# A change to a kernel

A Trainium2 kernel in raw Bass. Each change is traced through the code before it is run; then its result is given, and at the end why.

## The inputs

From the reference program:

~~~python
kernel_name = 'mk_decoder_preln_d1_seqx_r4_1e4f9d'
~~~

The reference program's inputs, by name, type and shape:

~~~text
x: float32 [2, 512, 1024]
ctx_4096: float32 [2, 1024, 1024]
L0_attn_q_codes: int32 [1024, 4096]
L0_attn_q_scales: float32 [8, 4096]
L0_attn_k_codes: int32 [1024, 1024]
L0_attn_k_scales: float32 [8, 1024]
L0_attn_v_codes: int32 [1024, 1024]
L0_attn_v_scales: float32 [8, 1024]
L0_attn_o_codes: int32 [4096, 1024]
L0_attn_o_scales: float32 [32, 1024]
L0_xattn_x1_scale: float32 [1]
L0_xattn_x1_zp: float32 [1]
L0_xattn_x2_scale: float32 [1]
L0_xattn_x2_zp: float32 [1]
L0_ffn_weight: float32 [1024, 1024]
~~~

## The kernel

This version passes the check below. Parts that the changes do not touch are left out, as marked.

~~~python
from contextlib import ExitStack
import numpy as np
import concourse.bass as bass
from concourse import mybir
ALU = mybir.AluOpType
ACT = mybir.ActivationFunctionType
AX_X = mybir.AxisListType.X
F32 = mybir.dt.float32
F16 = mybir.dt.float16
BF16 = mybir.dt.bfloat16
I32 = mybir.dt.int32
P = 128
B, S, D = 2, 512, 1024
NH, NKV, HD, GS = 32, 8, 128, 128
RF = NH // NKV
TT = B * S // P
TB = S // P
KB = D // P
CTX = 1024
NB = D // S
# ... lines 21 to 29 left out
H_UP = 2.0 ** 10
W_UP = 2.0 ** 12
# ... lines 32 to 37 left out
CHUNK = 8 * PIECE
KV_STREAM = 4 * 8
# ... lines 40 to 47 left out
V_TILES = 2 * TT
K_RING = 4
K_BY_ACT = 2
K_BY_DVE = KB - K_BY_ACT
K_ALONE = 2
V_ALONE = 4
V_STAGES = 8
PAIRS = ([("V", i) for i in range(V_ALONE, V_TILES - 1)] + [("Q", b) for b in range(B)] + [("V", V_TILES - 1)])
Q_PAIR = PAIRS.index(("Q", 0))
K_PLACE = [0, 4, 1, 5, 2, 6, 3, 7]
V_CUT_AT = {x: (8 + 2 * x, 9 + 2 * x) for x in range(4)}
Q_CUT_AT = {x: x - 8 for x in range(8, 8 + FIRST_PIECES)}
ABS_FROM = 3
ABS_AT = {x: (2 * (x - ABS_FROM), 2 * (x - ABS_FROM) + 1) for x in range(ABS_FROM, ABS_FROM + KB)}
TABLE_AT = 6
CB = D // P
UNITS = CB // B
O_LAG = 3
# ... lines 66 to 71 stand in the diff
WF_FROM = (NKV - WF_PAIRS + 1) * SLOTS
def wf_late(p):
    if p < KB:
        return p
    return p - WF_FROM + KB - 1 if p > WF_FROM else None
def wf_early(p):
    if p < KB:
        return p + 1 if p + 1 < KB else None
    return p - WF_FROM + KB if p >= WF_FROM else None
def wf_loads(p):
    if p == 0:
        return [1, 2]
    if p < KB:
        return [p + 2]
    u = p - WF_FROM + KB + 1
    return [u] if p > WF_FROM and u < WF_UNITS else []
TWO_FROM = N_UNITS - CB
# ... lines 89 to 118 left out
def build(nc, x_in, ctx_in, codes, scales, q_scales, q_scalars, ffn_w, rope_cos, rope_sin, ident_in, mask_in, out):
    with ExitStack() as ctx:
# ... lines 121 to 124 left out
        def sem(name):
            return ctx.enter_context(nc.semaphore(name))
        x_acc = sb("x_acc", [P, TT, D], F32)
        hT = sb("hT", [P, 2, KB, TT * P], F16)
        k_sb = sb("k_sb", [P, NKV, 2, B * S], F16)
        v_sb = sb("v_sb", [P, NKV, 2, TT, HD], F16)
        w_a = sb("w_a", [P, 2, CHUNK], F16)
        w_b = sb("w_b", [P, 2, CHUNK], F16)
        work = sb("work", [P, 4, D], F32)
# ... lines 134 to 167 left out
        o_codes = w_b[:, 0, 0:CHUNK // 2].rearrange("p (h n) -> p h n", h=RING)
        wf_words = w_b[:, 0, CHUNK // 2:CHUNK].bitcast(F32)
        wf_halves = w_b[:, 0, CHUNK - 2 * WF_W:CHUNK].rearrange("p (l n) -> p l n", l=2)
        prob16 = w_b[:, 1, 0:2 * TURN_W].rearrange("p (l n) -> p l n", l=2)
        i1 = w_b[:, 1, 0:2 * D].bitcast(BF16).rearrange("p (r n) -> p r n", r=2)
        scale_rows, abs_in = x_acc[:, 5, 0:PIECE], [x_acc[:, 4, r * S:(r + 1) * S] for r in range(2)]
        k_rows = ctx_raw[0:KV_STREAM, :]
        v_weights = [w_b, x_acc[:, 0:4, :].rearrange("p r n -> p (r n)").bitcast(F16).rearrange(
            "p (l n) -> p l n", l=2)]
        i2_place = [k_sb[:, :, :, :].bitcast(BF16),
                    v_sb[:, :, :, :, :].rearrange("p h l t d -> p h l (t d)").bitcast(BF16)]
        xs = words(hT[:, :, :, :], "p l k t -> p (l k t)", TT)
        xn = [prob[:, 0:D], work[:, 0, :]]
        cc = words(w_a[:, :, :], "p l n -> p (l n)", 4)[:, 0:4:2, :]
        i1_T = probT[:, :, :, :].rearrange("p l k t -> p (l k t)")[:, 0:2 * D].bitcast(BF16).rearrange(
            "p (r k t) -> p r k t", r=2, k=KB)
# ... lines 184 to 189 stand in the diff
            return k_sb[:, NKV // 2 + r // 2, r % 2, :].bitcast(I32)
        def v_scaled_in(m):
            r = m % V_STAGES
            return v_flat[:, NKV // 2 + r // 2, r % 2 * B * S:(r % 2 + 1) * B * S].bitcast(F32)
        def v_piece(m, l):
            return v_weights[m // 8][:, l, m % 8 * PIECE:(m % 8 + 1) * PIECE]
        def k_codes(head, kb, n=P):
            at = K_PLACE[head] % 4 * KB * P + kb * P
            return w_a[:, K_PLACE[head] // 4, at:at + n]
        def k_sum_of(m, j):
            return prob[:, j * S:(j + 1) * S] if m % 2 == 0 else x_acc[:, 6, j * S:(j + 1) * S]
        def k_part(m, l):
            return k_sb[:, m % NKV, l, m // NKV * S:(m // NKV + 1) * S]
        late_swap, late_rot = (x_acc[:, 7, j * S:(j + 1) * S] for j in range(2))
        def k_scale_of(m, kb):
            n = 2 * (m % NKV) + kb // 4
            return k_scale[:, kb % 4, n:n + 1]
        def v_part(i, l):
            return v_sb[:, i // TT * RF:(i // TT + 1) * RF, l, i % TT, :]
        def bw_pair(q, l):
            if q == 0:
                return w_a[:, l, CHUNK // 2:CHUNK].rearrange("p (j n) -> p j n", j=2)
            return (k_sb[:, :, :, :], v_sb[:, :, :, :, :].rearrange("p h j t d -> p h j (t d)"))[l][
                :, NKV - WF_PAIRS - 1 + q, :, :]
# ... lines 214 to 224 left out
        proj_ps, out_ps, score_ps, side_ps = psum("proj_ps"), psum("out_ps"), psum("score_ps"), psum("side_ps")
        o_banks = [proj_ps, out_ps]
# ... lines 227 to 239 left out
        x_landed = [sem(f"x_landed{t}") for t in range(TT)]
# ... lines 241 to 315 left out
        xs_landed = [sem(f"xs_landed{t}") for t in range(TT)]
# ... lines 317 to 327 left out
        wf_diff = sem("wf_diff")
        wf_added = sem("wf_added")
        wf_hi = sem("wf_hi")
        wf_split = sem("wf_split")
        wf_turned = sem("wf_turned")
        x1_normed = sem("x1_normed")
        x1_scaled = sem("x1_scaled")
        x1_shifted = sem("x1_shifted")
        x1_clipped = sem("x1_clipped")
        x1_rounded = sem("x1_rounded")
        i1_ready = sem("i1_ready")
        i1_turned = sem("i1_turned")
        i1T_ready = sem("i1T_ready")
        xat_done = sem("xat_done")
        x2_ready = sem("x2_ready")
        h3_ready = sem("h3_ready")
# ... lines 344 to 349 stand in the diff
        x_rows = x_in.rearrange("b (t p) d -> (b t) p d", p=P)
        out_rows = out.rearrange("b (t p) d -> (b t) p d", p=P)
        ctx_rows = ctx_in.rearrange("b (k p) d -> (b k) p d", p=P)
        wf_rows = ffn_w.rearrange("(k p) d -> k p d", p=P)
        def q_region(i):
            return w_a, i // B % RING * KB * P + i % B * PIECE
        def prob_runs(part):
            for a, b in TURN_RUNS[part]:
                w = sum(qb + 1 for qb in range(a, b)) * P
                yield SCORE_AT[a], a * TURN_STEP * P, w
        def unit_of(i, k):
            h, b = divmod(i, B)
            return h + b, (0 if b else UNITS) + k
        def score_bank(i, u):
            return (3 * i + u) % 2
        def known(n):
# ... lines 366 to 378 left out
        def _(sp):
            def load_piece(n, r):
                sp.dma_start(stage_c[:, r, :], codes[bass.ds(n, 1), :, :].rearrange("a p n -> (a p) n"))\
                    .then_inc(stage_landed[r], 16)
                sp.dma_start(stage_s[:, r, :],
                             scales[bass.ds(n, 1), :].broadcast_to([P, PIECE])).then_inc(stage_landed[r], 16)
            def load_o(n, r):
                sp.dma_start(stage_o[:, r, :], codes[bass.ds(n, 1), :, :].rearrange("a p n -> (a p) n"))\
                    .then_inc(o_landed[r], 16)
            def load_x(t):
                sp.dma_start(x_acc[:, t, :], x_rows[t]).then_inc(x_landed[t], 16)
            def load_k(m):
                if m >= 2:
                    sp.wait_ge(k_cut, m - 1)
                sp.dma_start(stage_c[:, m % 2, :], codes[m]).then_inc(k_landed[m % 2], 16)
            def load_v(m):
                n = 2 * NKV + m
                if m >= V_STAGES:
                    sp.wait_ge(v_cut, m - V_STAGES + 1)
                sp.dma_start(v_codes_in(m), codes[n]).then_inc(v_landed[m % V_STAGES], 16)
                sp.dma_start(v_scaled_in(m), scales[n:n + 1, :].broadcast_to([P, PIECE]))\
# ... lines 400 to 402 left out
            sp.dma_start(k_rows, scales[0:KV_STREAM, :]).then_inc(k_rows_landed, 16)
# ... lines 404 to 428 left out
            sp.dma_start(scale_rows, scales[SCALE_ROW:SCALE_ROW + P, :]).then_inc(scale_rows_landed, 16)
            sp.wait_ge(k_cut, 2 * NKV)
            for n in range(FIRST_PIECES):
                if n >= 2:
                    sp.wait_ge(piece_done, n - 1)
                load_piece(KV_STREAM + n, n % 2)
            sp.wait_ge(piece_done, FIRST_PIECES - 1)
            load_piece(q_index(0, 0), 0)
            def next_pieces(g, i):
                p = g * SLOTS + i
                after = (g, i + 1) if i + 1 < SLOTS else (g + 1, 0)
                if not (known(p) and FIRST_PIECES + p + 1 >= N_CUT):
                    sp.wait_ge(piece_done, p + FIRST_PIECES)
                    load_piece(q_index(*after), (i + 1) % 2)
                if not (known(p) and p + 1 >= N_SLOTS):
                    if not (known(p) and p == 0):
                        sp.wait_ge(q_ready, p + 1)
                        sp.wait_ge(o_codes_done, p)
                    load_o(o_index(*after), (i + 1) % 2)
            def turn(p):
                for l, done in ((0, prob_hi), (1, prob_lo)):
                    for part, (qa, qz) in enumerate(TURN_PARTS):
                        sp.wait_ge(v_done, V_TILES)
                        if l == 0 and part == 0 and not (known(p) and p == 0):
                            sp.wait_ge(pv_done, p)
                        sp.wait_ge(done[part], p + 1)
                        a, z = qa * TURN_STEP, qz * TURN_STEP + qz + 1
                        sp.dma_start_transpose(probT[:, l, a:z, :], prob16[:, l, a * P:z * P])\
                            .then_inc(prob_turned, 16)
            def load_wf(u):
                q, t = divmod(u, KB)
                if u >= 3:
                    sp.wait_ge(wf_added, u - 1)
                sp.dma_start(wf_place(u)[0], wf_rows[t][:, q * WF_W:(q + 1) * WF_W]).then_inc(wf_landed[u % 2], 16)
            def turn_wf(u):
                q, t = divmod(u, KB)
                for l, done in ((0, wf_hi), (1, wf_split)):
                    sp.wait_ge(done, u + 1)
                    sp.dma_start_transpose(bw_pair(q, l)[:, :, t * P:(t + 1) * P], wf_halves[:, l, :])\
                        .then_inc(wf_turned, 16)
            def load_xs(t):
                sp.dma_start(xs[:, t, :], x_rows[t]).then_inc(xs_landed[t], 16)
            def body(g, with_ctx=False):
                for i in range(SLOTS):
                    p = g * SLOTS + i
                    next_pieces(g, i)
                    if known(p):
                        if p == 0:
                            sp.wait_ge(v_done, V_TILES)
                            sp.wait_ge(k_done, KB * K_TILES)
                        for u in wf_loads(p):
                            load_wf(u)
                        if wf_late(p) is not None:
                            turn_wf(wf_late(p))
                    if known(p) and p == N_SLOTS - 1:
                        sp.wait_ge(q_done, N_SLOTS)
                        load_xs(0)
                        load_xs(1)
                    turn(p)
            each_group(sp, body)
# ... lines 489 to 497 stand in the diff
            def three_products(o, stat, mov, first, last):
                pe.matmul(o, stat(0), mov(0), start=first, stop=False)
                pe.matmul(o, stat(0), mov(1), start=False, stop=False)
                return pe.matmul(o, stat(1), mov(0), start=False, stop=last)
            def k_group(m, kb):
                n, head, b = m * KB + kb, m % NKV, m // NKV
                if kb == 0:
                    pe.wait_ge(h_ready, 2 * TB * (b + 1))
                if n == 0:
                    pe.wait_ge(k_scale_ready, 1)
                if kb % 4 == 0:
                    pe.wait_ge(k_cut, 2 * head + kb // 4 + 1)
                if n >= K_RING:
                    of, at = divmod(n - K_RING, KB)
                    if at < K_BY_ACT:
                        pe.wait_ge(k_first, of * K_BY_ACT + at + 1)
                    else:
                        pe.wait_ge(k_rest, of * K_BY_DVE + at - K_BY_ACT + 1)
                for l in range(2):
                    mm = pe.matmul(k_bank(n), k_codes(head, kb), hT[:, l, kb, b * S:(b + 1) * S],
                                   start=l == 0, stop=l == 1)
                mm.then_inc(k_done, 1)
            def v_group(i, kb):
                c, j = divmod(i, TT)
# ... lines 522 to 526 left out
                mm = three_products(proj_ps[:, i % 2, :], lambda l: hT[:, l, kb, j * P:(j + 1) * P],
                                    lambda l: v_weights[c][:, l, kb * PIECE:(kb + 1) * PIECE], kb == 0, kb == KB - 1)
                if kb == KB - 1:
                    mm.then_inc(v_done, 1)
            def turn_h(t):
# ... lines 532 to 534 left out
                for u in range(2):
                    for k in range(4):
                        mm = pe.transpose(h_bank(t)[:, u, k * P:(k + 1) * P],
                                          hn[:, t % 4, (4 * u + k) * P:(4 * u + k + 1) * P], ident[:, :])
                    mm.then_inc(h_turned, 1)
            def turn_k_rows():
                pe.wait_ge(k_rows_landed, 16)
                for c in range(KB // 2):
                    mm = pe.transpose(out_ps[:, 0, c * KV_STREAM:(c + 1) * KV_STREAM], k_rows[:, c * P:(c + 1) * P],
                                      ident[0:KV_STREAM, 0:KV_STREAM])
                mm.then_inc(k_rows_turned, 1)
            def turn_scales():
                pe.wait_ge(scale_rows_landed, 16)
                pe.wait_ge(h_ready, 2 * TT)
                for c in range(UNITS):
                    mm = pe.transpose(pv_ps[:, c * P:(c + 1) * P], scale_rows[:, c * P:(c + 1) * P], ident[:, :])
                mm.then_inc(scale_rows_turned, 1)
            def q_part(g, i, kbs):
                h, b = divmod(i, B)
                p = g * SLOTS + i
                if kbs[0] == 0:
                    pe.wait_ge(piece_done, g * SLOTS + (2 * h + 2))
                    if known(p) and p == 0:
                        pe.wait_ge(h_ready, 2 * TT)
                    elif known(p) and p == 1:
                        pe.wait_ge(o_table_ready, 1)
                    elif known(p) and p <= FIRST_PIECES:
# ... lines 562 to 564 left out
                for kb in kbs:
                    mm = three_products(q_bank(p), lambda l: w_a[:, l, (h % RING * KB + kb) * P:(h % RING * KB + kb + 1) * P],
                                        lambda l: hT[:, l, kb, b * S:(b + 1) * S], kb == 0, kb == KB - 1)
                if kbs[-1] == KB - 1:
                    mm.then_inc(q_done, 1)
# ... lines 570 to 584 left out
            turn_h(TT - 1)
# ... lines 586 to 594 left out
            def scores(p, i, g, u):
# ... lines 596 to 606 left out
                for qb, off in SCORE_UNITS[u]:
# ... lines 608 to 613 left out
                    mm = pe.matmul(o, q[1], k[0], start=False, stop=True)
                mm.then_inc(s_done[u], 1)
            def weigh(p, i, g):
# ... lines 617 to 623 left out
                for kb, l, m in order + [(0, 1, 0)]:
                    at = kb + kb * TURN_STEP
                    mm = pe.matmul(pv_ps[:, kb * P:S],
# ... lines 627 to 629 left out
                mm.then_inc(pv_done, 1)
            def o_unit(p, i, k):
# ... lines 632 to 641 left out
                for b in range(B):
                    for l in range(2):
                        mm = pe.matmul(o[:, b, :], o_codes[:, h % RING, cb * P:(cb + 1) * P],
                                       ao[:, h % 2, l, b * S:(b + 1) * S], start=l == 0, stop=l == 1)
                mm.then_inc(o_done, 1)
# ... lines 647 to 686 left out
            def two_units(b, k):
# ... lines 688 to 696 left out
                for x in range(2):
                    for l in range(2):
                        mm = pe.matmul(o_banks[n % 2][:, x, :],
                                       o_codes[:, (NH - 1) % RING, (2 * k + x) * P:(2 * k + x + 1) * P],
                                       ao[:, (NH - 1) % 2, l, b * S:(b + 1) * S], start=l == 0, stop=l == 1)
                mm.then_inc(o_done, 1)
            def column_sums(b, h):
# ... lines 704 to 708 left out
                for k in range(KB):
                    mm = pe.matmul(col_ps(b, h), ones_b[:, :], i2_tile(b * KB + k)[:, h * S:(h + 1) * S],
                                   start=(k == 0), stop=(k == KB - 1))
                mm.then_inc(col_summed, 1)
            def turn_y(t):
                pe.wait_ge(o_added, N_UNITS - UNITS if t < TB else N_UNITS - len(LATE_UNITS))
                if t >= TB:
                    pe.wait_ge(o_joined, len(LATE_UNITS))
                if t >= 2:
                    pe.wait_ge(*((x1_first, 1) if t == 2 else (y_copied, t - 2)))
                for c in range(CB):
                    mm = pe.transpose(o_banks[t % 2][:, c // UNITS, c % UNITS * P:(c % UNITS + 1) * P],
                                      x_acc[:, c, t * P:(t + 1) * P], ident[:, :])
                mm.then_inc(y_turned, 1)
            def turn_i1(t):
                pe.wait_ge(i1_ready, t + 1)
                if t == 0:
                    pe.wait_ge(cc_ready, B * NB)
                if t >= 1:
                    pe.wait_ge(i1T_ready, t)
                i1_ps = q_ps.bitcast(BF16)
                for k in range(KB):
                    mm = pe.transpose(i1_ps[:, k * P:(k + 1) * P], i1[:, t % 2, k * P:(k + 1) * P], ident_b[:, :])
# ... lines 732 to 738 stand in the diff
                    for k in range(KB):
                        mm = pe.matmul(score_ps[:, h, :], i1_T[:, t % 2, k, :],
                                       i2_tile(b * KB + k)[:, h * S:(h + 1) * S],
                                       start=(k == 0), stop=(k == KB - 1))
                    mm.then_inc(xat_done, 1)
            def turn_h3(t):
                pe.wait_ge(h3_ready, t + 1)
                for u in range(2):
                    if t == 0:
                        pe.wait_ge(y_copied, TT - 1)
                    else:
                        pe.wait_ge(h3_split, 2 * t - 1 + u)
                    for k in range(4):
                        mm = pe.transpose(out_ps[:, u, k * P:(k + 1) * P],
                                          h3[t % 2][:, (4 * u + k) * P:(4 * u + k + 1) * P], ident[:, :])
                    mm.then_inc(h3_turned, 1)
            def dense(t):
                if t == 0:
                    pe.wait_ge(wf_turned, 2 * 16 * WF_UNITS)
# ... lines 758 to 763 stand in the diff
                        mm = three_products(proj_ps[:, h, :], lambda l: h3_T[:, t % 2, l, k, :],
                                            lambda l: bw_pair(k // 2, l)[:, k % 2, h * S:(h + 1) * S], k == 0, k == KB - 1)
                        if t == 0 and k == 3:
                            turn_i1(h + 1)
# ... lines 768 to 775 stand in the diff
            each_group(pe, body)
            column_sums(0, 1)
            o_unit(N_SLOTS, 0, 2)
            column_sums(1, 0)
            o_unit(N_SLOTS, 0, 3)
            for k in range(UNITS):
                two_units(0, k)
            for t in range(TB):
                turn_y(t)
            weigh(N_SLOTS - 1, SLOTS - 1, NKV - 1)
            column_sums(1, 1)
            two_units(1, 0)
            two_units(1, 1)
            turn_i1(0)
            two_units(1, 2)
            cross(0, (0,))
            two_units(1, 3)
            cross(0, (1,))
# ... lines 794 to 800 stand in the diff
        @block.scalar
        def _(act):
            act.dma_start(ident[:, :], ident_in).then_inc(const_landed, 16)
            act.dma_start(swapped[:, 0:P], mask_in).then_inc(const_landed, 16)
            n_root = [0]
            def next_roots(k, c0=0):
                n_root[0] += 1
                act.wait_ge(var_ready, n_root[0])
                act.activation(root[:, 1, c0:c0 + k], root[:, 0, c0:c0 + k], ACT.Sqrt).then_inc(root_ready, 1)
            def piece(n, r, region, up, free):
                w, col = region
                act.wait_ge(piece_scaled, n + 1)
                act.wait_ge(*free)
                act.activation(w[:, 0, col:col + PIECE], stage_s[:, r, :], ACT.Copy, scale=up)\
                    .then_inc(piece_hi, 1)
            def swap(src, done):
                act.activation(swapped[0:64, :], src[64:128, :], ACT.Copy)
                act.activation(swapped[64:128, :], src[0:64, :], ACT.Copy).then_inc(done, 1)
            def h_part(t):
                for u in range(2):
                    act.wait_ge(h_turned, 2 * t + u + 1)
                    act.activation(hT[:, 0, 4 * u:4 * u + 4, t * P:(t + 1) * P],
                                   h_bank(t)[:, u, :].rearrange("p (k t) -> p k t", k=4), ACT.Copy, scale=H_UP)\
                        .then_inc(h_hi, 1)
            def v_scales(m):
                act.wait_ge(v_landed[m % V_STAGES], 32 * (m // V_STAGES + 1))
                act.activation(v_scaled_in(m), v_scaled_in(m), ACT.Copy, scale=W_UP).then_inc(v_up, 1)
            def v_upper(m):
                act.wait_ge(v_scaled, m + 1)
                act.activation(v_piece(m, 0), v_scaled_in(m), ACT.Copy).then_inc(v_hi, 1)
            def k_evict(m, kb):
# ... lines 832 to 834 left out
                act.activation(k_sum_of(m, kb), k_bank(m * KB + kb), ACT.Copy, scale=k_scale_of(m, kb))\
# ... lines 836 to 843 left out
            def late_swaps():
                act.wait_ge(k_joined, K_TILES)
                y = k_sum_of(K_TILES - 1, 0)
                act.activation(late_swap[0:64, :], y[64:128, :], ACT.Copy)
                act.activation(late_swap[64:128, :], y[0:64, :], ACT.Copy).then_inc(k_swapped, 1)
            def late_upper():
                act.wait_ge(k_summed, K_TILES)
                act.activation(k_part(K_TILES - 1, 0), late_rot, ACT.Copy).then_inc(k_hi, 1)
            def k_upper(m):
# ... lines 853 to 855 left out
                act.activation(k_part(m, 0), rot[:, :], ACT.Copy).then_inc(k_hi, 1)
            def v_evict(i):
                act.wait_ge(v_done, i + 1)
                act.activation(v_part(i, 0), proj_ps[:, i % 2, :].rearrange("p (h d) -> p h d", h=RF), ACT.Copy,
                               scale=1.0 / (H_UP * W_UP)).then_inc(v_hi_done, 1)
# ... lines 861 to 867 left out
            def q_hi(p):
# ... lines 869 to 871 left out
                act.activation(q_sb[:, 0, :], rot[:, :], ACT.Copy).then_inc(q_hi_done, 1)
            def exps(p, i, u):
# ... lines 874 to 876 left out
                for qb, off in SCORE_UNITS[u]:
                    w, c = (qb + 1) * P, SCORE_COL[qb]
                    ins = act.activation(prob[:, SCORE_AT[qb]:SCORE_AT[qb] + w],
                                         score_ps[:, score_bank(i, u), off:off + w], ACT.Exp,
                                         bias=neg_max[:, c:c + 1], scale=-1.0, accum_out=row_sum[:, c:c + 1])
                ins.then_inc(exp_done, 1)
            def o_cut(p, i):
# ... lines 884 to 889 left out
                act.activation(o_codes[:, h % RING, b * PIECE:(b + 1) * PIECE], stage_o[:, i % 2, :], ACT.Copy,
# ... lines 891 to 894 left out
            def prob_split(p, part):
# ... lines 896 to 898 left out
                for at, to, w in prob_runs(part):
                    ins = act.activation(prob16[:, 0, to:to + w], prob[:, at:at + w], ACT.Copy)
                ins.then_inc(prob_hi[part], 1)
            def ao_part(p, i):
# ... lines 903 to 906 left out
                act.activation(ao[:, h % 2, 0, b * S:(b + 1) * S], pv_ps, ACT.Copy, scale=O_UP / P_UP)\
# ... lines 908 to 911 left out
            def abs_part(a):
                t, h = divmod(a, 2)
                act.wait_ge(abs_landed[h], 16 * t + 16)
                act.activation(abs_in[h], abs_in[h], ACT.Abs, scale=1.0 / D,
# ... lines 916 to 925 left out
            def wf_upper(u):
# ... lines 927 to 929 left out
                act.activation(wf_halves[:, 0, :], wf_place(u)[1], ACT.Copy, scale=F_UP).then_inc(wf_hi, 1)
            def slot(g, i, with_ctx=False):
# ... lines 932 to 951 left out
                if with_ctx:
                    act.wait_ge(ctx_landed, q * 16 + 16)
                    act.activation(ctx_raw[:, :], ctx_raw[:, :], ACT.Identity, scale=scal[:, 5:6],
# ... lines 955 to 961 left out
                if with_ctx:
                    act.wait_ge(ctx_clipped, q + 1)
                    act.activation(ctx_raw[:, :], ctx_raw[:, :], ACT.Copy, bias=ROUND).then_inc(ctx_rounded, 1)
# ... lines 965 to 976 left out
                if with_ctx:
                    act.wait_ge(ctx_rounded, q + 1)
                    act.activation(dst, ctx_raw[:, :], ACT.Copy, bias=-(ROUND + Q_MID)).then_inc(ctx_free, 1)
# ... lines 980 to 1064 left out
            def column_part(b, h):
                act.wait_ge(col_summed, b * NB + h + 1)
                act.activation(cc[:, b, h * S:(h + 1) * S], col_ps(b, h), ACT.Identity, scale=scal[:, 6:7],
                               bias=scal[:, 10:11]).then_inc(cc_ready, 1)
            def y_copy(t):
                act.wait_ge(y_turned, t + 1)
                act.activation(x1_rows(t), o_banks[t % 2][:, :, :].rearrange("p h (k t) -> p (h k) t", t=P), ACT.Copy)\
                    .then_inc(y_copied, 1)
            def x1_round(t):
                act.wait_ge(x1_clipped, t - 1)
                act.activation(xn[t % 2], xn[t % 2], ACT.Copy, bias=ROUND).then_inc(x1_rounded, 1)
            def x1_scale(t):
                act.wait_ge(x1_normed, t + 1)
                act.activation(xn[t % 2], xn[t % 2], ACT.Identity, scale=scal[:, 4:5],
                               bias=scal[:, 1:2]).then_inc(x1_scaled, 1)
            def x1_sum(t):
                if t < 2:
                    act.wait_ge(x1_shifted, t + 1)
                else:
# ... lines 1084 to 1090 stand in the diff
            def o_scale(k):
                n = TWO_FROM + UNITS + k
                act.wait_ge(o_done, n + 1)
                for x in range(2):
                    cb = 2 * k + x
                    ins = act.activation(late_unit(k)[:, x, :], o_banks[n % 2][:, x, :], ACT.Copy,
                                         scale=o_now[:, (NH - 1) % 2, cb:cb + 1])
                ins.then_inc(o_scaled, 1)
            def i1_T_part(t):
                act.wait_ge(i1_turned, t + 1)
                if t == 0:
                    act.wait_ge(pv_done, N_SLOTS)
                act.activation(i1_T[:, t % 2, :, :].rearrange("p k t -> p (k t)"),
                               q_ps.bitcast(BF16), ACT.Copy).then_inc(i1T_ready, 1)
            def h3_part(t):
                for u in range(2):
                    act.wait_ge(h3_turned, 2 * t + u + 1)
# ... lines 1108 to 1113 stand in the diff
            column_part(0, 1)
            column_part(1, 0)
            y_copy(1)
            next_roots(1)
            y_copy(2)
            y_copy(3)
            ao_part(N_SLOTS - 1, SLOTS - 1)
            x1_scale(0)
            column_part(1, 1)
            x1_sum(0)
            i1_T_part(0)
            for u in LATE_UNITS:
                o_scale(u)
            y_copy(4)
            y_copy(5)
            next_roots(3)
            y_copy(6)
# ... lines 1131 to 1140 stand in the diff
                if more:
                    x1_scale(t + 2)
                if t == 0:
                    x1_sum(1)
# ... lines 1145 to 1151 stand in the diff
        @block.gpsimd
        def _(pool):
            def sine(swap_done, n, done):
                pool.wait_ge(swap_done, n + 1)
                pool.tensor_tensor(swapped[:, :], swapped[:, :], sin_t[:, :], ALU.mult).then_inc(done, 1)
            def norm(qb):
                at, w, col = SCORE_AT[qb], (qb + 1) * P, SCORE_COL[qb]
                return pool.tensor_scalar(prob[:, at:at + w], prob[:, at:at + w], row_inv[:, col:col + 1], P_UP,
                                          ALU.mult, ALU.mult)
            def prob_rest(p, part):
                pool.wait_ge(prob_hi[part], p + 1)
                for at, to, w in prob_runs(part):
                    ins = pool.tensor_tensor(prob16[:, 1, to:to + w], prob[:, at:at + w], prob16[:, 0, to:to + w],
                                             ALU.subtract)
                ins.then_inc(prob_lo[part], 1)
            def q_lo(p):
                pool.wait_ge(q_hi_done, p + 1)
                pool.tensor_tensor(q_sb[:, 1, :], rot[:, :], q_sb[:, 0, :], ALU.subtract).then_inc(q_ready, 1)
            def k_convert(m):
                pool.wait_ge(k_landed[m % 2], 16 * (m // 2 + 1))
                pool.tensor_scalar(k_codes(m // 2, m % 2 * 4, PIECE), stage_c[:, m % 2, :], -CODE_ZERO, 1.0,
                                   ALU.add, ALU.mult).then_inc(k_cut, 1)
            def v_lower(m):
                pool.wait_ge(v_hi, m + 1)
                pool.tensor_tensor(v_piece(m, 1), v_scaled_in(m), v_piece(m, 0), ALU.subtract).then_inc(v_cut, 1)
# ... lines 1177 to 1179 left out
            def k_lower(m):
                pool.wait_ge(k_hi, m + 1)
                pool.tensor_tensor(k_part(m, 1), rot[:, :], k_part(m, 0), ALU.subtract).then_inc(k_ready, 1)
# ... lines 1183 to 1219 left out
            def wf_clip(u):
                raw, _ = wf_place(u)
# ... lines 1222 to 1279 left out
            for t in range(4, TT):
                x1_add(t)
                x1_clip(t - 1)
            x1_clip(TT - 1)
        @block.vector
        def _(dve):
# ... lines 1286 to 1295 left out
            def row_roots(k, last, c0=0, between=lambda: None):
# ... lines 1297 to 1306 left out
                then_own(dve.tensor_tensor(root[:, 3, cs], root[:, 2, cs], root[:, 0, cs], ALU.mult))
                then_own(dve.tensor_tensor(root[:, 3, cs], root[:, 3, cs], root[:, 2, cs], ALU.mult))
                then_own(dve.tensor_scalar(root[:, 3, cs], root[:, 3, cs], -0.5, 1.5, ALU.mult, ALU.add))
                then_own(dve.tensor_tensor(root[:, 3, cs], root[:, 3, cs], root[:, 2, cs], ALU.mult))
            def normalise(dst, src, c):
                return dve.tensor_scalar(dst, src, mean_var[:, c, 0:1], root[:, 3, c:c + 1], ALU.subtract, ALU.mult)
            def piece_scale(n, r):
                dve.wait_ge(stage_landed[r], (n - r) * 16 + 32)
                dve.scalar_tensor_tensor(stage_s[:, r, :], stage_c[:, r, :], -CODE_ZERO, stage_s[:, r, :],
                                         ALU.add, ALU.mult).then_inc(piece_scaled, 1)
            def piece_lo(n, r, region, up):
                w, col = region
                dve.wait_ge(piece_hi, n + 1)
                dve.scalar_tensor_tensor(w[:, 1, col:col + PIECE], stage_s[:, r, :], up, w[:, 0, col:col + PIECE],
                                         ALU.mult, ALU.subtract).then_inc(piece_done, 1)
            def v_scale(m):
                dve.wait_ge(v_up, m + 1)
                dve.scalar_tensor_tensor(v_scaled_in(m), v_codes_in(m), -CODE_ZERO, v_scaled_in(m),
                                         ALU.add, ALU.mult).then_inc(v_scaled, 1)
            def k_add(m, *kbs):
                for kb in kbs:
# ... lines 1328 to 1333 left out
                    dve.scalar_tensor_tensor(y, k_bank(m * KB + kb), k_scale_of(m, kb), y, ALU.mult, ALU.add)\
                        .then_inc(k_rest, 1)
            def k_cos(m):
# ... lines 1337 to 1343 left out
                dve.tensor_tensor(rot[:, :], k_sum_of(m, 0), cos_t[:, :], ALU.mult).then_inc(k_cosed, 1)
# ... lines 1345 to 1348 left out
            def late_join():
# ... lines 1350 to 1353 left out
                dve.tensor_tensor(late_rot, k_sum_of(m, 0), cos_t[:, :], ALU.mult).then_inc(k_cosed, 1)
            def late_sum():
                dve.wait_ge(k_swapped, K_TILES)
                dve.tensor_tensor(late_swap, late_swap, sin_t[:, :], ALU.mult).then_inc(k_sined, 1)
# ... lines 1358 to 1360 left out
            def late_lower():
                m = K_TILES - 1
                dve.wait_ge(k_hi, K_TILES)
                dve.tensor_tensor(k_part(m, 1), late_rot, k_part(m, 0), ALU.subtract).then_inc(k_ready, 1)
            def v_rest(i):
                dve.wait_ge(v_hi_done, i + 1)
                dve.scalar_tensor_tensor(v_part(i, 1), proj_ps[:, i % 2, :].rearrange("p (h d) -> p h d", h=RF),
                                         1.0 / (H_UP * W_UP), v_part(i, 0), ALU.mult, ALU.subtract).then_inc(v_ready, 1)
# ... lines 1369 to 1376 left out
            def h_split(t, us=range(2)):
                for u in us:
                    dve.wait_ge(h_hi, 2 * t + u + 1)
                    dve.scalar_tensor_tensor(hT[:, 1, 4 * u:4 * u + 4, t * P:(t + 1) * P],
                                             h_bank(t)[:, u, :].rearrange("p (k t) -> p k t", k=4), H_UP,
                                             hT[:, 0, 4 * u:4 * u + 4, t * P:(t + 1) * P],
                                             ALU.mult, ALU.subtract).then_inc(h_ready, 1)
            def k_scales():
                dve.wait_ge(k_rows_turned, 1)
                turned = out_ps[:, 0, 0:KB // 2 * KV_STREAM].rearrange("p (c r) -> p c r", r=KV_STREAM)
                dve.tensor_scalar(k_scale[:, :, :], turned[:, :, 0:2 * NKV], K_UP, None, ALU.mult)\
# ... lines 1388 to 1440 left out
            dve.tensor_scalar(scal[:, 6:7], scal[:, 1:2], -1.0, Q_MID, ALU.mult, ALU.add)
            dve.tensor_scalar(scal[:, 7:8], scal[:, 3:4], -1.0, Q_MID, ALU.mult, ALU.add)
            dve.tensor_scalar(scal[:, 8:9], scal[:, 3:4], -float(CTX), Q_MID * CTX, ALU.mult, ALU.add)
            dve.tensor_tensor(scal[:, 9:10], scal[:, 0:1], scal[:, 2:3], ALU.mult)
            then_own(dve.tensor_scalar(scal[:, 10:11], scal[:, 3:4], -float(CTX), Q_MID * CTX, ALU.mult, ALU.add))
            dve.tensor_tensor(scal[:, 10:11], scal[:, 10:11], scal[:, 6:7], ALU.mult).then_inc(ctx_free, 1)
            dve.memset(ones_b[:, :], 1.0).then_inc(scal_ready, 1)
            def q_cos(p):
                dve.wait_ge(q_swapped, p + 1)
                dve.tensor_tensor(q_bank(p), q_bank(p), cos_t[:, :], ALU.mult).then_inc(q_cosed, 1)
# ... lines 1451 to 1458 left out
            def scale_table():
                dve.wait_ge(scale_rows_turned, 1)
                turned = pv_ps.rearrange("p (c r) -> p r c", c=UNITS)
                for s0, row, step, n in O_ROWS:
                    ins = dve.tensor_scalar(o_table[:, s0:s0 + n, :], turned[:, row:row + (n - 1) * step + 1:step, :],
                                            1.0 / O_UP, None, ALU.mult)
                ins.then_inc(o_table_ready, 1)
                dve.wait_ge(o_table_ready, 1)
            def wf_difference(u):
# ... lines 1468 to 1471 left out
                dve.scalar_tensor_tensor(diff, diff, wf_mean[:, 0, u % KB:u % KB + 1], raw, ALU.mult, ALU.subtract)\
                    .then_inc(wf_diff, 1)
            def wf_lower(u):
                dve.wait_ge(wf_hi, u + 1)
                dve.scalar_tensor_tensor(wf_halves[:, 1, :], wf_place(u)[1], F_UP, wf_halves[:, 0, :],
                                         ALU.mult, ALU.subtract).then_inc(wf_split, 1)
# ... lines 1478 to 1532 left out
            def o_add(p, i, k):
# ... lines 1534 to 1538 left out
                if known(p) and p < O_LAG + B:
                    ins = dve.tensor_scalar(y, u, s, None, ALU.mult)
                else:
                    ins = dve.scalar_tensor_tensor(y, u, s, y, ALU.mult, ALU.add)
                ins.then_inc(o_added, 1)
            def add_two(b, k):
                dve.wait_ge(o_done, TWO_FROM + b * UNITS + k + 1)
                u = o_banks[k % 2]
                for x in range(2):
                    y, cb = x_acc[:, 2 * k + x, b * S:(b + 1) * S], 2 * k + x
                    ins = dve.scalar_tensor_tensor(y, u[:, x, :], o_now[:, (NH - 1) % 2, cb:cb + 1], y, ALU.mult, ALU.add)
                ins.then_inc(o_added, 1)
            def ao_rest(p, i):
                h, b = divmod(i, B)
                dve.wait_ge(ao_hi, p + 1)
                dve.scalar_tensor_tensor(ao[:, h % 2, 1, b * S:(b + 1) * S], pv_ps, O_UP / P_UP,
                                         ao[:, h % 2, 0, b * S:(b + 1) * S], ALU.mult, ALU.subtract)\
# ... lines 1556 to 1640 left out
            def x1_quant(t):
                dve.wait_ge(x1_scaled, t + 1)
                then_own(dve.tensor_scalar(xn[t % 2], xn[t % 2], 0.0, ROUND, ALU.max, ALU.add))
                dve.tensor_scalar(xn[t % 2], xn[t % 2], ROUND + QMAX, ROUND + Q_MID,
                                  ALU.min, ALU.subtract).then_inc(x1_shifted, 1)
            def x2_part(t, between=lambda: None):
                b = t // TB
                dve.wait_ge(i1_ready, t + 1)
                then_own(dve.tensor_tensor(sums[:, 6:7], sums[:, 4 + t % 2:5 + t % 2], scal[:, 7:8], ALU.mult))
                for h in range(NB):
                    dve.wait_ge(xat_done, 2 * t + h + 1)
                    y = (rot, swapped)[h][:, :]
                    if h:
                        between()
                    dve.scalar_tensor_tensor(y, score_ps[:, h, :], sums[:, 6:7], cc[:, b, h * S:(h + 1) * S],
                                             ALU.add, ALU.add).then_inc(x2_ready, 1)
                dve.wait_ge(x2_ready, 2 * t + 2)
                for h in range(NB):
                    x1 = x1_rows(t, h)
                    ins = dve.scalar_tensor_tensor(x1, by_block((rot, swapped)[h][:, :]), scal[:, 9:10], x1,
                                                   ALU.mult, ALU.add)
                then_own(ins)
            def h3_norm(t):
                normalise(by_block(h3[t % 2]), x1_rows(t), 0).then_inc(h3_ready, 1)
            def h3_lo(t):
                for u in range(2):
                    dve.wait_ge(h3_hi, 2 * t + u + 1)
                    dve.scalar_tensor_tensor(h3_T[:, t % 2, 1, 4 * u:4 * u + 4, :],
# ... lines 1669 to 1674 stand in the diff
                dve.scalar_tensor_tensor(x2, by_block(proj_ps[:, h, :]), 1.0 / (H_UP * F_UP), x2, ALU.mult, ALU.add)\
                    .then_inc(y_ready, 1)
            each_group(dve, body)
            for k in range(UNITS):
                add_two(0, k)
            x1_part()
            wf_lower(WF_UNITS - 1)
            row_roots(1, x1_stats(0, 0))
            dve.wait_ge(prob_lo[1], N_SLOTS)
            x1_norm(0, 0)
            ao_rest(N_SLOTS - 1, SLOTS - 1)
            x1_quant(0)
            add_two(1, 0)
            add_two(1, 1)
            x1_stats(1, 1)
            dve.wait_ge(cc_ready, B * NB)
# ... lines 1691 to 1693 left out
            for t in range(TT):
                more = t + 2 < TT
                if t:
                    x2_part(t)
                    last = row_stats(0, t)
                if more and t:
                    last = x1_stats(1, t + 2)
                if t:
                    row_roots(2 if more else 1, last)
                    h3_norm(t)
                if t == 0:
                    x1_norm(1, 1)
                    h3_lo(t)
                    x1_norm(2, 2)
                    x1_quant(1)
                elif more:
# ... lines 1710 to 1717 stand in the diff
def _pairs_apart(w):
    r, n = w.shape
    return w.reshape(r, n // HD, HD // 2, 2).transpose(0, 1, 3, 2).reshape(r, n)
def _stream(q, k, v, o, rows):
    q, k = _pairs_apart(q), _pairs_apart(k)
    def heads(w, h, half):
        t = w[:, h * HD:(h + 1) * HD].reshape(KB, rows, HD)[half * 4:half * 4 + 4]
        return t.transpose(1, 0, 2).reshape(rows, PIECE)
    pieces = []
    for c in range(2):
        pieces += [heads(k, c * RF + h, half) for h in range(RF) for half in range(2)]
    for c in range(2):
        pieces += [v.reshape(KB, rows, NKV * HD)[kb][:, c * PIECE:(c + 1) * PIECE] for kb in range(KB)]
    pieces += [heads(q, h, half) for h in range(RF) for half in range(2)]
    o = o.reshape(NH, rows, D)
    for g in range(NKV):
        for i in range(SLOTS):
            for _, (kind, a, b) in slot_pieces(i, g == 0, g == NKV - 1):
# ... lines 1736 to 1740 left out
def _rope_tables():
# ... lines 1742 to 1744 left out
    undo = np.float32(1.0 / (H_UP * W_UP))
# ... lines 1746 to 1748 left out
def kernel(**inputs):
# ... lines 1750 to 1774 left out
    out = nc.dram_tensor("out_0_dram", (B, S, D), F32, kind="ExternalOutput").ap()
# ... lines 1776 to 1778 left out
~~~

## The check

Each version is built for the chip and then run in the instruction-level simulator with its race detector on. The run must end, and the outputs must be finite and agree with the reference within bounds. A version can fail by a data race, a semaphore race, a deadlock, NaN or inf, wrong values, a read of memory that it has not written, or a refusal by the build. The simulator fills memory that was never written with NaN and refuses most reads of bytes that still belong to an earlier tile.

## Change 1, to the kernel above

~~~diff
--- before.py
+++ after.py
@@ -66,6 +66,8 @@
 O_BACK = UNITS * O_LAG
 N_UNITS = NH * CB
 RING = 2
+H3_BY_PE = 2
+I1_BY_PE = 3
 WF_PAIRS = KB // 2
 WF_UNITS = WF_PAIRS * KB
 WF_W = 2 * P
@@ -184,6 +186,7 @@
         h3 = [stage_c[:, :, :].bitcast(F32).rearrange("p r n -> p (r n)"),
               stage_s[:, :, :].rearrange("p r n -> p (r n)")]
         h3_T = w_b[:, 0, :].rearrange("p (r l k t) -> p r l k t", r=2, l=2, k=KB)
+        h3_halves = w_b[:, 1, 2 * D:4 * D].rearrange("p (l n) -> p l n", l=2)
         v_flat = v_sb[:, :, :, :, :].rearrange("p h j t d -> p h (j t d)")
         def v_codes_in(m):
             r = m % V_STAGES
@@ -344,6 +347,11 @@
         h3_turned = sem("h3_turned")
         h3_hi = sem("h3_hi")
         h3_split = sem("h3_split")
+        h3_upper = sem("h3_upper")
+        h3_lower = sem("h3_lower")
+        h3_up_turned = [[sem(f"h3_up_turned{r}_{u}") for u in range(2)] for r in range(2)]
+        h3_low_turned = [sem(f"h3_low_turned{r}") for r in range(2)]
+        i1_by_dma = [sem(f"i1_by_dma{r}") for r in range(2)]
         ffn_done = sem("ffn_done")
         y_ready = sem("y_ready")
         out_stored = sem("out_stored")
@@ -489,9 +497,29 @@
             turn_wf(WF_UNITS - 1)
             for t in range(2, TT):
                 load_xs(t)
-            for t in range(TT):
+            def store(t):
                 sp.wait_ge(y_ready, 2 * t + 2)
                 sp.dma_start(out_rows[t].rearrange("p (k t) -> p k t", t=P), x1_rows(t)).then_inc(out_stored, 16)
+            def i1_by_queue(t):
+                sp.wait_ge(xat_done, 2 * (t - 2) + 2)
+                sp.wait_ge(i1_ready, t + 1)
+                sp.dma_start_transpose(i1_T[:, t % 2, :, :], i1[:, t % 2, :]).then_inc(i1_by_dma[t % 2], 16)
+            def h3_by_queue(t):
+                sp.wait_ge(ffn_done, 2 * (t - 2) + 2)
+                for u in range(2):
+                    sp.wait_ge(h3_upper, 2 * (t - H3_BY_PE) + u + 1)
+                    sp.dma_start_transpose(h3_T[:, t % 2, 0, 4 * u:4 * u + 4, :], h3_halves[:, 0, u * S:(u + 1) * S])\
+                        .then_inc(h3_up_turned[t % 2][u], 16)
+                sp.wait_ge(h3_lower, t - H3_BY_PE + 1)
+                sp.dma_start_transpose(h3_T[:, t % 2, 1, :, :], h3_halves[:, 1, :]).then_inc(h3_low_turned[t % 2], 16)
+            store(0)
+            i1_by_queue(I1_BY_PE)
+            for t in range(H3_BY_PE, TT):
+                h3_by_queue(t)
+                store(t - 1)
+                if t + 2 < TT:
+                    i1_by_queue(t + 2)
+            store(TT - 1)
             sp.wait_ge(out_stored, 16 * TT)
         @block.tensor
         def _(pe):
@@ -732,7 +760,10 @@
                 mm.then_inc(i1_turned, 1)
             def cross(t, halves=range(NB)):
                 b = t // TB
-                pe.wait_ge(i1T_ready, t + 1)
+                if t < I1_BY_PE:
+                    pe.wait_ge(i1T_ready, t + 1)
+                else:
+                    pe.wait_ge(i1_by_dma[t % 2], 16 * ((t - I1_BY_PE) // 2 + 1))
                 for h in halves:
                     if t >= 1:
                         pe.wait_ge(x2_ready, 2 * t - 1 + h)
@@ -758,6 +789,20 @@
                 for h in range(NB):
                     if t >= 1:
                         pe.wait_ge(y_ready, 2 * t - 1 + h)
+                    if t >= H3_BY_PE:
+                        for k in range(KB):
+                            if h == 0 and k % 4 == 0:
+                                pe.wait_ge(h3_up_turned[t % 2][k // 4], 16 * ((t - H3_BY_PE) // 2 + 1))
+                            for l in range(2):
+                                pe.matmul(proj_ps[:, h, :], h3_T[:, t % 2, 0, k, :],
+                                          bw_pair(k // 2, l)[:, k % 2, h * S:(h + 1) * S], start=(k, l) == (0, 0), stop=False)
+                        if h == 0:
+                            pe.wait_ge(h3_low_turned[t % 2], 16 * ((t - H3_BY_PE) // 2 + 1))
+                        for k in range(KB):
+                            mm = pe.matmul(proj_ps[:, h, :], h3_T[:, t % 2, 1, k, :],
+                                           bw_pair(k // 2, 0)[:, k % 2, h * S:(h + 1) * S], start=False, stop=k == KB - 1)
+                        mm.then_inc(ffn_done, 1)
+                        continue
                     for k in range(KB):
                         if h == 0 and k % 4 == 0:
                             pe.wait_ge(h3_split, 2 * t + 1 + k // 4)
@@ -768,8 +813,6 @@
                     mm.then_inc(ffn_done, 1)
                     if t == 0 and h == 0:
                         cross(1)
-                    if t and h == 0 and t + 2 < TT:
-                        turn_i1(t + 2)
             def body(g, with_ctx=False):
                 for i in range(SLOTS):
                     slot(g, i)
@@ -794,7 +837,8 @@
             for t in range(TB, TT):
                 turn_y(t)
             for t in range(TT):
-                turn_h3(t)
+                if t < H3_BY_PE:
+                    turn_h3(t)
                 if 0 < t < TT - 1:
                     cross(t + 1)
                 dense(t)
@@ -1084,7 +1128,9 @@
                     act.wait_ge(x1_rounded, t - 1)
                 if t == 0:
                     act.wait_ge(prob_turned, TURNED * N_SLOTS)
-                if t >= 2:
+                if t >= 2 + I1_BY_PE:
+                    act.wait_ge(i1_by_dma[t % 2], 16 * ((t - 2 - I1_BY_PE) // 2 + 1))
+                elif t >= 2:
                     act.wait_ge(i1_turned, t - 1)
                 act.activation(i1[:, t % 2, :], xn[t % 2], ACT.Copy, bias=0.0 if t < 2 else -(ROUND + Q_MID),
                                accum_out=sums[:, 4 + t % 2:5 + t % 2]).then_inc(i1_ready, 1)
@@ -1108,6 +1154,13 @@
                     act.activation(h3_T[:, t % 2, 0, 4 * u:4 * u + 4, :],
                                    out_ps[:, u, :].rearrange("p (k t) -> p k t", k=4), ACT.Copy, scale=H_UP)\
                         .then_inc(h3_hi, 1)
+            def h3_high(t):
+                act.wait_ge(h3_ready, t + 1)
+                for u in range(2):
+                    if t > H3_BY_PE:
+                        act.wait_ge(h3_up_turned[(t - 1) % 2][u], 16 * ((t - 1 - H3_BY_PE) // 2 + 1))
+                    act.activation(h3_halves[:, 0, u * S:(u + 1) * S], h3[t % 2][:, u * S:(u + 1) * S], ACT.Copy, scale=H_UP)\
+                        .then_inc(h3_upper, 1)
             each_group(act, body)
             act.preload_act_table(ACT.Sqrt)
             wf_upper(WF_UNITS - 1)
@@ -1131,10 +1184,12 @@
             y_copy(7)
             for t in range(TT):
                 more = t + 2 < TT
-                if 0 < t < TT - 1:
+                if 0 < t < I1_BY_PE - 1:
                     i1_T_part(t + 1)
                 if t:
                     next_roots(2 if more else 1)
+                if t >= H3_BY_PE:
+                    h3_high(t)
                 if t == 0:
                     h3_part(t)
                     x1_scale(1)
@@ -1145,7 +1200,7 @@
                     i1_T_part(1)
                 if more:
                     x1_round(t + 2)
-                if t:
+                if 0 < t < H3_BY_PE:
                     h3_part(t)
                 if more:
                     x1_sum(t + 2)
@@ -1669,6 +1724,12 @@
                                              out_ps[:, u, :].rearrange("p (k t) -> p k t", k=4), H_UP,
                                              h3_T[:, t % 2, 0, 4 * u:4 * u + 4, :],
                                              ALU.mult, ALU.subtract).then_inc(h3_split, 1)
+            def h3_low(t):
+                dve.wait_ge(h3_upper, 2 * (t - H3_BY_PE) + 2)
+                if t > H3_BY_PE:
+                    dve.wait_ge(h3_low_turned[(t - 1) % 2], 16 * ((t - 1 - H3_BY_PE) // 2 + 1))
+                dve.scalar_tensor_tensor(h3_halves[:, 1, :], h3[t % 2], H_UP, h3_halves[:, 0, :],
+                                         ALU.mult, ALU.subtract).then_inc(h3_lower, 1)
             def y_part(t, h):
                 dve.wait_ge(ffn_done, 2 * t + h + 1)
                 x2 = x1_rows(t, h)
@@ -1710,8 +1771,11 @@
                     x1_norm(t + 2, 1)
                 if t:
                     y_part(t - 1, 0)
+                if t >= H3_BY_PE:
+                    h3_low(t)
                 if t:
                     y_part(t - 1, 1)
+                if 0 < t < H3_BY_PE:
                     h3_lo(t)
             y_part(TT - 1, 0)
             y_part(TT - 1, 1)
~~~

### Trace

1. The diff, in order.
   - Constants `H3_BY_PE = 2`, `I1_BY_PE = 3`.
   - View `h3_halves`: columns 2048..4095 of `w_b[:, 1]`, two F16 rows of 1024.
   - Ten semaphores: `h3_upper`, `h3_lower`, four `h3_up_turned`, two `h3_low_turned`, two `i1_by_dma`.
   - SP: `store`, `i1_by_queue` for t=3..7, `h3_by_queue` for t=2..7.
   - PE: `cross` picks its wait; `dense` gets a branch for t>=2; `turn_i1(t + 2)` goes; `turn_h3` only for t<2.
   - ACT: the `i1` slot wait in `x1_sum`; new `h3_high`; `i1_T_part` and `h3_part` limited.
   - DVE: new `h3_low`; `h3_lo` limited to t=0,1.

2. Who else uses the bytes of `h3_halves`? `prob16` is `w_b[:, 1, 0:2 * TURN_W]` and may reach past 2048. Its last readers are the prob transposes. ACT waits `prob_turned, TURNED * N_SLOTS` in `x1_sum(0)`, ahead of `h3_high(2)` on the same queue. DVE's `h3_low(2)` waits `h3_upper`, so it follows. `i1` ends at column 2048, so the two views abut without overlap. `h3_T` is in `w_b[:, 0]`. Other views made in lines 134 to 167 are left out.

3. Are the new operands legal? The transposes are issued from SP, 2-byte, SBUF to SBUF, 128 partitions, widths 512 and 1024. The Trainium skill asks for HWDGE, 2-byte data and an SBUF destination for a DMA transpose. It also warns that two transposing streams corrupt each other; every printed transpose is on SP, one stream. `probT[:, l, a:z, :]` from `prob16[:, l, a * P:z * P]` has the same block form, so block k of the source becomes `[:, k, :]`, as `pe.transpose` gave it.

4. Is the arithmetic unchanged? `h3_high` writes f16(h·H_UP). `h3_low` computes h·H_UP minus that. `dense` sums stat 0 with mov 0 and 1 over eight k, then stat 1 with mov 0. These are the three products in another order. `start` is true only at (0,0) and `stop` only at the last k of the second loop; each h has its own bank `proj_ps[:, h, :]`.

5. The `i1` counts.
   - `x1_sum`: t=4 waits `i1_turned` 3, met by `turn_i1(0)`, (1), (2), the latter two inside `dense(0)`. t=5 waits `i1_by_dma[1]`>=16 (tile 3), t=6 `[0]`>=16 (tile 4), t=7 `[1]`>=32 (tiles 3 and 5).
   - `cross`: t=3 gives 16, t=4 16, t=5 32, t=6 32, t=7 48. Each names its own tile.
   - `i1_T_part(2)` still runs at t=1 for `cross(2)`.
   - `i1_by_queue(3)` waits `xat_done` 4, so `cross(1)` has left slot 1.

6. Could `i1_by_dma[1]` pass early because several DMAs share it? Tile 5 is issued after `xat_done` 8, which follows `cross(3)`, which waited for tile 3's 16. Its `i1_ready` 6 follows `x1_sum(5)`, which waited too. One transfer at a time is in flight per semaphore.

7. The `h3` counts. `dense(2)` and `dense(3)` wait 16 on slots 0 and 1, `dense(4)` 32, `dense(7)` 16*(5//2+1)=48. `h3_high(3)` waits slot 0 at 16, t=4 slot 1 at 16, t=7 slot 0 at 48 (tiles 2, 4, 6). `h3_low` has the same indices. Tile 4 on slot 0 is issued after `ffn_done` 6, past `dense(2)`, and after `h3_upper` 5, past ACT's wait in `h3_high(3)`; its low half follows `h3_lower` 3, past DVE's wait in `h3_low(3)`.

8. Can `h3_high(t)` overwrite the high half while `h3_low(t - 1)` on DVE still reads it? ACT's explicit up-turn wait covers only the DMA. But ACT also waits `h3_ready, t + 1`, raised by `h3_norm(t)`, which stands after `h3_low(t - 1)` on DVE with `y_part`, `x2_part` and `row_roots` between. The Trainium skill calls the VectorE queue strict FIFO. Its stale-data warning concerns a read after a write, and the cross-engine order here rests on a later instruction's completion.

9. Is `h3[t % 2]` safe from `h3_norm(t)`? Readers of t-2 are ACT's `h3_high(t - 2)` and DVE's own `h3_low(t - 2)`; that one waited for both `h3_upper` increments. For tiles 0 and 1 the PE readers are covered by `h3_hi` in `h3_lo`.

10. Removed waits. `turn_i1(3..7)` took PE waits on `i1_ready`; the SP queue now carries them. Does `sums[:, 4 + t % 2]` lose protection? `x1_sum(t + 2)` follows `x1_norm(t + 2)`, issued on DVE after `x2_part(t)` has read it. `xn[t % 2]` is held by DVE's `i1_ready` wait in `x2_part`.

11. `h3_T` slot reuse: `ffn_done` 2(t-2)+2 is the last matmul of `dense(t - 2)`. That matmul followed the waits on the slot's earlier writers, including tiles 0 and 1 written by ACT and DVE. The W conversion words in the upper part of `w_b[:, 0]` precede `dense(0)`, which waits `wf_turned`.

12. Deadlock at the first trip. SP: `store(0)` needs `y_ready` 2, from DVE pass 1. `i1_by_queue(3)` needs `x1_sum(3)`, ACT pass 1. `h3_by_queue(2)` needs `h3_high(2)`, fed by `h3_norm(2)`, and `h3_low(2)`, which stands before `y_part(1, 1)`. PE's `cross(3)` needs only `x2_part(2)` and tile 3; `dense(2)` half 0 then needs `y_ready` 3, from `y_part(1, 0)`. Nothing closes a loop.

13. Middle and last trips. At SP pass 4, `store(3)` needs DVE pass 4, and `i1_by_queue(6)` needs ACT's `x1_sum(6)` in pass 4, which waits for tile 4 from SP pass 2. `h3_low(5)` waits tile 4's low turn, already issued ahead of that store. At t=7, `cross(7)` runs in PE pass 6 on the tile queued in SP pass 5, after `store(4)`, which needs DVE pass 5. Each wait reaches back to an earlier pass or an earlier line. After the loop comes `store(7)`, total 128 on `out_stored`.

14. Semaphores grow by ten; the full list is left out, so the total cannot be formed.

15. No fault follows from the printed lines. The riskiest new access is ACT's rewrite of `h3_halves[:, 0]` against the DVE read, closed by `act.wait_ge(h3_ready, t + 1)` behind `h3_low(t - 1)` in DVE order. The residual risk is an unseen alias or an SP ordering through left-out waits. The forecast is a pass.

Verdict before the run: it passes the check (chance of passing: 85 in 100).

### Result

The version passed the check. It also gave the right result on a Trainium2 chip.

## Why change 1 passed

A near version failed with a semaphore race:

~~~text
SemaphoreRace: SP (I-1266) increments semaphore 243:i1_by_dma from 16 to 32 and is not ordered after PE (I-6177)'s wait for it >= 16, which can be met by SP (I-1254) (incremented it to 16) and also by this update: on hardware the wait may pass after either.
~~~

From that version to this one (the hunks that bear on the fault; 2 others are left out):

~~~diff
--- before.py
+++ after.py
@@ -350,7 +350,7 @@
         h3_upper = sem("h3_upper")
         h3_lower = sem("h3_lower")
-        h3_up_turned = [sem(f"h3_up_turned{u}") for u in range(2)]
-        h3_low_turned = sem("h3_low_turned")
-        i1_by_dma = sem("i1_by_dma")
+        h3_up_turned = [[sem(f"h3_up_turned{r}_{u}") for u in range(2)] for r in range(2)]
+        h3_low_turned = [sem(f"h3_low_turned{r}") for r in range(2)]
+        i1_by_dma = [sem(f"i1_by_dma{r}") for r in range(2)]
         ffn_done = sem("ffn_done")
         y_ready = sem("y_ready")
@@ -504,5 +504,5 @@
                 sp.wait_ge(xat_done, 2 * (t - 2) + 2)
                 sp.wait_ge(i1_ready, t + 1)
-                sp.dma_start_transpose(i1_T[:, t % 2, :, :], i1[:, t % 2, :]).then_inc(i1_by_dma, 16)
+                sp.dma_start_transpose(i1_T[:, t % 2, :, :], i1[:, t % 2, :]).then_inc(i1_by_dma[t % 2], 16)
             def h3_by_queue(t):
                 sp.wait_ge(ffn_done, 2 * (t - 2) + 2)
@@ -510,7 +510,7 @@
                     sp.wait_ge(h3_upper, 2 * (t - H3_BY_PE) + u + 1)
                     sp.dma_start_transpose(h3_T[:, t % 2, 0, 4 * u:4 * u + 4, :], h3_halves[:, 0, u * S:(u + 1) * S])\
-                        .then_inc(h3_up_turned[u], 16)
+                        .then_inc(h3_up_turned[t % 2][u], 16)
                 sp.wait_ge(h3_lower, t - H3_BY_PE + 1)
-                sp.dma_start_transpose(h3_T[:, t % 2, 1, :, :], h3_halves[:, 1, :]).then_inc(h3_low_turned, 16)
+                sp.dma_start_transpose(h3_T[:, t % 2, 1, :, :], h3_halves[:, 1, :]).then_inc(h3_low_turned[t % 2], 16)
             store(0)
             i1_by_queue(I1_BY_PE)
@@ -764,5 +764,5 @@
                     pe.wait_ge(i1T_ready, t + 1)
                 else:
-                    pe.wait_ge(i1_by_dma, 16 * (t - I1_BY_PE + 1))
+                    pe.wait_ge(i1_by_dma[t % 2], 16 * ((t - I1_BY_PE) // 2 + 1))
                 for h in halves:
                     if t >= 1:
@@ -793,10 +793,10 @@
                         for k in range(KB):
                             if h == 0 and k % 4 == 0:
-                                pe.wait_ge(h3_up_turned[k // 4], 16 * (t - H3_BY_PE + 1))
+                                pe.wait_ge(h3_up_turned[t % 2][k // 4], 16 * ((t - H3_BY_PE) // 2 + 1))
                             for l in range(2):
                                 pe.matmul(proj_ps[:, h, :], h3_T[:, t % 2, 0, k, :],
                                           bw_pair(k // 2, l)[:, k % 2, h * S:(h + 1) * S], start=(k, l) == (0, 0), stop=False)
                         if h == 0:
-                            pe.wait_ge(h3_low_turned, 16 * (t - H3_BY_PE + 1))
+                            pe.wait_ge(h3_low_turned[t % 2], 16 * ((t - H3_BY_PE) // 2 + 1))
                         for k in range(KB):
                             mm = pe.matmul(proj_ps[:, h, :], h3_T[:, t % 2, 1, k, :],
@@ -1130,5 +1130,5 @@
                     act.wait_ge(prob_turned, TURNED * N_SLOTS)
                 if t >= 2 + I1_BY_PE:
-                    act.wait_ge(i1_by_dma, 16 * (t - 2 - I1_BY_PE + 1))
+                    act.wait_ge(i1_by_dma[t % 2], 16 * ((t - 2 - I1_BY_PE) // 2 + 1))
                 elif t >= 2:
                     act.wait_ge(i1_turned, t - 1)
~~~

The riskiest place is a wait that counts DMA completions while the next transpose of the same kind may already be in flight. In the near version all `i1` transposes raised one `i1_by_dma`. `i1_by_queue(4)` waits only `xat_done` 6, reached at the end of `cross(2)`, and `i1_ready` 5; neither implies that `cross(3)` has passed its wait for 16, or that tile 3's increments have all arrived. So SP I-1266 (16 to 32; likely tile 4) was not ordered after PE I-6177's wait for 16 (likely `cross(3)`), which I-1254 (likely tile 3) was meant to meet.

The deciding rule comes from the message, and the Trainium skill's DMA page agrees: a DMA's 16 increments arrive per engine, so two DMAs in flight on one semaphore can fill the count before the first has landed.

This version uses `then_inc(i1_by_dma[t % 2], 16)`. Tile 5, the next to raise tile 3's semaphore, waits `xat_done` 8, which follows `cross(3)` and its wait; its `i1_ready` 6 also follows ACT's wait in `x1_sum(5)`.

By the code, `h3_up_turned` did not have the same weakness where `h3_high(3)` waits for tile 2's 16, as it does here: tile 3's high halves need `ffn_done` 4 and `h3_upper` 3 and 4, and neither implies that `dense(2)` has passed its waits, but ACT raises each `h3_upper` only after its wait for tile 2's 16 on the same half, so the new increments come after those that `dense(2)` counts. `h3_low_turned` did not have it either: tile 3's low half needs `h3_lower` 2, which `h3_low(3)` raises on DVE after `y_part(2, 0)` has waited `ffn_done` 5, and that follows the wait for the low half in `dense(2)`. With two slots, tile 4 needs `ffn_done` 6. No message names those semaphores.

The trace in hindsight. Step 6 decided it: it asked whether two DMAs sharing `i1_by_dma[1]` could meet an early wait and closed it with `xat_done` 8 and `i1_ready` 6. Step 7 does the same for the `h3` semaphores with `ffn_done` 6, `h3_upper` 5 and `h3_lower` 3; the counts recompute as written.

Step 2 rests partly on left-out lines 134 to 167, step 14 on the unseen semaphore list, and step 10's chain to `x1_sum` passes through left-out Pool lines. The result settles in the simulator that no alias there raced, and that the build found room for the ten semaphores. The chip run shows a right result, not that every schedule is safe.

To carry over. When DMA transposes on one queue are pipelined, check for each completion wait that the next DMA raising that same semaphore is issued only after the wait has passed, or after the increments that the wait counts have all arrived; here slot-indexed semaphores matched the `t - 2` issue guards.
